# A change to a kernel

A Trainium2 kernel in raw Bass. Each change is traced through the code before it is run; then its result is given, and at the end why.

## The inputs

From the reference program:

~~~python
kernel_name = 'mk_pixart_seq_d4_seqx_r8_919e9a'
~~~

The reference program's inputs, by name, type and shape:

~~~text
x: float32 [8, 256, 128]
cond_1024: float32 [8, 128]
ctx_768: float32 [8, 1601, 96]
L0_xcond_ln1_w: float32 [128]
L0_xcond_ln1_b: float32 [128]
L0_xcond_g1_w: float32 [128, 128]
L0_xcond_g1_b: float32 [128]
L0_xcond_b1_w: float32 [128, 128]
L0_xcond_b1_b: float32 [128]
L0_xcond_ln2_w: float32 [128]
L0_xcond_ln2_b: float32 [128]
L0_xcond_g2_w: float32 [128, 128]
L0_xcond_g2_b: float32 [128]
L0_xcond_b2_w: float32 [128, 128]
L0_xcond_b2_b: float32 [128]
L0_xcond_sa_wq: float32 [128, 1024]
L0_xcond_sa_wkv: float32 [128, 2048]
L0_xcond_sa_wo: float32 [1024, 128]
L0_xcond_sa_bo: float32 [128]
L0_xcond_ca_lnc_w: float32 [96]
L0_xcond_ca_lnc_b: float32 [96]
L0_xcond_ca_wq: float32 [128, 1024]
L0_xcond_ca_wkv: float32 [96, 2048]
L0_xcond_ca_wo: float32 [1024, 128]
L0_xcond_ca_bo: float32 [128]
L0_xcond_ff_w1: float32 [128, 512]
L0_xcond_ff_b1: float32 [512]
L0_xcond_ff_w2: float32 [512, 128]
L0_xcond_ff_b2: float32 [128]
L1_xcond_W_ada: float32 [128, 768]
L1_xcond_b_ada: float32 [768]
L1_xcond_W_qkv: float32 [128, 384]
L1_xcond_b_qkv: float32 [384]
L1_xcond_W_proj: float32 [128, 128]
L1_xcond_b_proj: float32 [128]
L1_xcond_W_ctx: float32 [96, 128]
L1_xcond_b_ctx: float32 [128]
L1_xcond_W_q: float32 [128, 128]
L1_xcond_W_k: float32 [128, 128]
L1_xcond_W_v: float32 [128, 128]
L1_xcond_W_out: float32 [128, 128]
L1_xcond_b_out: float32 [128]
L1_xcond_W_fc1: float32 [128, 512]
L1_xcond_b_fc1: float32 [512]
L1_xcond_W_fc2: float32 [512, 128]
L1_xcond_b_fc2: float32 [128]
L2_xcond_n1_w: float32 [128, 256]
L2_xcond_n1_b: float32 [256]
L2_xcond_n2_w: float32 [128, 256]
L2_xcond_n2_b: float32 [256]
L2_xcond_n3_w: float32 [128, 256]
L2_xcond_n3_b: float32 [256]
L2_xcond_q1: float32 [128, 1024]
L2_xcond_k1: float32 [128, 1024]
L2_xcond_v1: float32 [128, 1024]
L2_xcond_o1_w: float32 [1024, 128]
L2_xcond_o1_b: float32 [128]
L2_xcond_q2: float32 [128, 1024]
L2_xcond_k2: float32 [96, 1024]
L2_xcond_v2: float32 [96, 1024]
L2_xcond_o2_w: float32 [1024, 128]
L2_xcond_o2_b: float32 [128]
L2_xcond_ff_w1: float32 [128, 1024]
L2_xcond_ff_b1: float32 [1024]
L2_xcond_ff_w2: float32 [512, 128]
L2_xcond_ff_b2: float32 [128]
L3_xcond_adaln_w: float32 [1152, 128]
L3_xcond_adaln_b: float32 [1152]
L3_xcond_qn_w: float32 [8]
L3_xcond_qn_b: float32 [8]
L3_xcond_kn_w: float32 [8]
L3_xcond_kn_b: float32 [8]
L3_xcond_ca_in_w: float32 [384, 128]
L3_xcond_ca_in_b: float32 [384]
L3_xcond_ca_out_w: float32 [128, 128]
L3_xcond_ca_out_b: float32 [128]
L3_xcond_cond_w: float32 [128, 96]
L3_xcond_cond_b: float32 [128]
L3_xcond_w1: float32 [512, 128]
L3_xcond_w3: float32 [512, 128]
L3_xcond_w2: float32 [128, 512]
~~~

## The kernel

This version passes the check below. Parts that the changes do not touch are left out, as marked.

~~~python
from contextlib import ExitStack
from dataclasses import dataclass
import concourse.bass as bass
from concourse import mybir
F32 = mybir.dt.float32
BF16 = mybir.dt.bfloat16
F16 = mybir.dt.float16
ALU = mybir.AluOpType
ACT = mybir.ActivationFunctionType
AX = mybir.AxisListType
P = 128
B, N, D = 8, 256, 128
M, DC = 1601, 96
H = 16
QT = N // P
CT = -(-M // P)
LAST = M - (CT - 1) * P
# ... lines 18 to 24 stand in the diff
    def __init__(self, sub, wide, cross, rope=False, src=None, time=0.0):
        self.sub, self.wide, self.cross, self.rope, self.src, self.time = sub, wide, cross, rope, src, time
        self.heads = 2 if wide else 4
        self.units = H // self.heads
        self.keys = M if cross else N
# ... lines 30 to 36 stand in the diff
        cuts = [-(-self.keys * i // pieces) for i in range(pieces + 1)]
        self.kc = [(a, b - a) for a, b in zip(cuts, cuts[1:])]
        self.ops = 1 + len(self.kc)
        per = 4 if cross or not wide else 2
        self.vjobs = [(t, min(per, self.kt - t)) for t in range(0, self.kt, per)]
        self.jobs = self.wide_jobs() if wide else self.narrow_jobs()
        kinds = [kind for kind, _, _ in self.jobs]
        self.shift_job = kinds.index("shift")
        self.last_max = len(kinds) - 1 - kinds[::-1].index("max")
        if wide:
            self.last_op = len(kinds) - 1 - kinds[::-1].index("op")
            self.last_low = len(kinds) - 1 - kinds[::-1].index("low")
            self.first_val = kinds.index("val")
            self.last_val = len(kinds) - 1 - kinds[::-1].index("val")
            self.sum_job = kinds.index("sum")
    def wide_jobs(self):
# ... lines 53 to 64 left out
        return out + [("shift", 0, 0)] + vals[2:] + end
    def narrow_jobs(self):
        if not self.cross:
            return [("max", (h, None), 0) for h in range(4)] + [("shift", 0, 0)]
        out = [("max", (h, q), k) for g in (0, 2) for q in range(QT) for k in range(len(self.kc)) for h in (g, g + 1)]
        return out + [("shift", 0, 0)]
    def rows(self, t):
# ... lines 72 to 77 stand in the diff
        6: Attention(6, True, False, time=7.0), 7: Attention(7, True, True, time=26.0)}
NARROW = {3: Attention(3, False, False, time=6.0), 4: Attention(4, False, True, src=0, time=21.0),
          9: Attention(9, False, False, time=6.0), 10: Attention(10, False, True, src=1, time=21.0)}
ATT = {**WIDE, **NARROW}
# ... lines 82 to 85 left out
BEFORE = {s: ATTS[i - 1] for i, s in enumerate([*sorted(ATT), END]) if i}
def prelude(s):
    if s == 0:
        return [("load", 0, 0), ("stats", 0, 0), ("ln", 0, 0)]
    out = []
    t, before = ATT.get(s), BEFORE[s]
    if not before.wide:
        out += [("turn", s, q) for q in range(QT)] + [("back", s, 0)]
    out.append(("project", s, 0))
    if s == 1:
        out += [("ctx", s, j) for j in range(8)] + [("gate", s, 0)]
    if t and t.src is not None:
        out += [("src", s, j) for j in range(len(t.kc))] + [("keys", s, j) for j in range(len(t.kc))]
        out += [("val", s, j) for j in range(len(t.vjobs))]
    if s - 1 in FFN:
        hidden = 2 if FFN[s - 1] < 2 else 4
        out += [("stats", s - 1, 0), ("ln", s - 1, 0)] + [("ff", s - 1, j) for j in range(hidden)] + [("ffout", s - 1, 0)]
    if s == END:
        return out
    out += [("stats", s, 0), ("ln", s, 0)]
    if s == 9:
        out += [("hn", s, 0), ("hn", s, 1)]
    if t.src is None and not t.wide:
        out += [("keys", s, 0)]
    if not t.wide:
        out += [("queries", s, 0)]
    if t.src is None and not t.wide:
        out += [("val", s, 0)]
    return out
QUIET = ("load", "stats", "low")
def takes_bank(kind):
    return kind not in QUIET
# ... lines 118 to 126 left out
def make_units():
    out, chunk, wide_at, narrow_at = [], 0, 0, 0
# ... lines 129 to 137 left out
UNITS = make_units()
# ... lines 139 to 154 left out
def make_order():
    out = []
    begins, ends, expanded, values_at, scores_at, scored, done = {}, {}, {}, {}, {}, {}, {}
# ... lines 158 to 160 left out
    def place_prelude(s, u, begin):
        nonlocal free
        at = free
# ... lines 164 to 167 left out
        for m in order:
# ... lines 169 to 171 left out
            if kind in ("turn", "project"):
                at = max(at, ends[BEFORE[s].sub, u])
            if kind == "keys" and ATT[s].cross and u % 2:
                at = max(at, expanded[s, u - 1] + 3.0)
            at += {("ctx", 4): 6.0, ("hn", 1): 5.0, ("ffout", 0): 2.5}.get((kind, j), 0.0)
            put(at, "pre", s, u, m)
            at += AFTER[kind] + (5.0 if kind == "project" and BEFORE[s].wide else 0.0)
        free = begins[s, u] = at
    def place_scores(un):
        for c in range(un.t.chunks):
            g = un.chunk + c
            if g < SLOTS:
# ... lines 184 to 191 stand in the diff
                if un.n and un.p == 0:
                    at = max(at, begins[un.t.sub, un.u] + (4.0 if un.t.wide else 9.0))
# ... lines 194 to 201 stand in the diff
        floor = scored[n - 2] + 0.001 if n >= 2 else -100.0 + 20.0 * n
        if un.p == 0:
            floor = max(floor, begins[t.sub, un.u])
        kinds = [kind for kind, _, _ in t.jobs]
        if not t.wide:
            before = [one for one in UNITS[:n] if not one.t.wide][-NK_SLOTS:]
            expand = begins[t.sub, un.u]
            if len(before) == NK_SLOTS:
                expand = max(expand, scored[before[0].n] + 0.001)
# ... lines 211 to 239 left out
        for j, kind in enumerate(kinds):
# ... lines 241 to 259 left out
    for un in UNITS:
# ... lines 261 to 268 left out
        for pair in range(t.pairs):
# ... lines 270 to 279 left out
def of_kind(s, kind):
    return [m for m, (k, _, _) in enumerate(prelude(s)) if k == kind]
def last_of(s, u):
    return LAST_UNIT[s, u]
def op_job(t, i):
    return t.jobs.index(("op", i, 1 if t.rope else 0))
def holds(one):
    if one[0] == "pre":
        kind, sub, j = prelude(one[1])[one[3]]
        on_act = kind in ("ctx", "src", "val", "back") or kind == "ff" and (FFN[sub] < 2 or j % 2 == 0)
        return "ACT" if on_act else "DVE", one
    t, j = UNITS[one[1]].t, one[2]
    kind, i, k = t.jobs[j]
# ... lines 293 to 298 stand in the diff
        self.wide = [un for un in UNITS if un.t.wide]
        self.narrow = [un for un in UNITS if not un.t.wide]
        for time, i, one in static:
            place = {"pre": self.pre, "job": self.job, "scores": self.scores, "values": self.values,
                     "close": self.close, "scale": self.scale, "copy": self.copy, "expand": self.expand,
                     "mask": self.mask}[one[0]]
            place((time, i), one)
    def part(self, engine, stream, due, what, dur, deps, lat=0.1):
        self.parts[engine, what] = (dur, lat, deps)
# ... lines 308 to 316 stand in the diff
        kind, sub, j = prelude(s)[m]
        t, before = ATT.get(s), BEFORE.get(s)
        here = lambda k: ("pre", s, u, k)
        pe, act, dve = ("PE", one), ("ACT", one), ("DVE", one)
        def on(engine, dur, *deps, what=one, lat=0.1):
            self.part(engine, "pre", due, what, dur, deps, lat)
        if kind == "load":
            on("DVE", 0.4, *([("SP", ("pre", 1, u - u % 2 - 1, of_kind(1, "ctx")[-1]))] if u >= 2 else []))
        elif kind == "stats":
            first = ("first", s, u, m)
            on("DVE", 0.8, what=first)
            on("POOL", 1.0, ("DVE", first))
# ... lines 329 to 332 left out
        elif kind == "ctx":
            if j in (0, 4):
                first = ("first", s, u, m)
# ... lines 336 to 353 left out
        elif kind in ("keys", "queries"):
# ... lines 355 to 413 left out
    def job(self, due, one):
        un, j = UNITS[one[1]], one[2]
        t, n = un.t, un.n
        kind, i, k = t.jobs[j]
# ... lines 418 to 424 left out
    def wide_job(self, due, one, un, t, n, j, kind, i, k, pe):
        at = un.wide_at
# ... lines 427 to 455 left out
        elif kind == "val":
            back = 2 if t.cross else VS_SLOTS
# ... lines 458 to 472 left out
    def narrow_job(self, due, one, un, t, n, j, kind, i, k, pe):
        if kind == "max":
            self.part("PE", "max", due, one, 0.21 if t.cross else 0.3, [("POOL", ("mask", n)), ("SP", ("expand", n))], 0.2)
            old = [("DVE", ("job", n - 2, UNITS[n - 2].t.shift_job))]
            self.part("DVE", "max", due, one, 0.58 if t.cross else 0.68, [pe, *old])
            return
        maxima = [("DVE", ("job", n, m)) for m in range(j)]
        old = self.narrow[un.narrow_at - 1] if un.narrow_at else None
        self.part("DVE", "shift", due, one, 0.2, maxima + ([("PE", ("job", old.n, old.t.shift_job))] if old else []))
        self.part("PE", "shift", due, one, 0.55, [("DVE", one)], 0.2)
        self.part("ACT", "shift", due, one, 1.6, [pe])
    def scores(self, due, one):
# ... lines 485 to 491 stand in the diff
            if t.wide:
# ... lines 493 to 509 stand in the diff
            elif un.p == 0:
                deps += [("ACT", ("pre", t.sub, un.u, m)) for m in of_kind(t.sub, "val")]
                if t.cross:
                    deps.append(("POOL", ("pre", t.sub, un.u, of_kind(t.sub, "val")[0])))
# ... lines 514 to 525 stand in the diff
        n = one[1]
        un = UNITS[n]
        deps = [("PE", ("values", n, un.t.pairs - 1))]
        if un.p == 0 and n:
            old = UNITS[n - 1]
            s = [*sorted(ATT), END][[*sorted(ATT), END].index(old.t.sub) + 1]
            deps.append(("PE", ("pre", s, old.u, of_kind(s, "project" if old.t.wide else "turn")[-1])))
        self.part("ACT", "close", due, one, 0.4, deps)
    def scale(self, due, one):
        un = UNITS[one[1]]
        self.part("POOL", "scale", due, one, 0.75, [("DVE", ("job", un.n, un.t.sum_job)), ("ACT", ("close", un.n))])
    def copy(self, due, one):
        un = UNITS[one[1]]
        self.part("SP", "copy", due, one, 1.4, [("ACT", ("job", un.n, un.t.last_op))], 2.2)
    def expand(self, due, one):
        un = UNITS[one[1]]
        deps = []
        if un.narrow_at >= NK_SLOTS:
            old = self.narrow[un.narrow_at - NK_SLOTS]
            deps.append(("PE", ("scores", old.chunk + old.t.chunks - 1)))
        if un.p == 0:
            s = un.t.sub
            deps.append(("DVE", ("pre", s, un.u, of_kind(s, "queries")[0])))
        self.part("SP", "expand", due, one, 4.1, deps, 2.2)
    def mask(self, due, one):
        un = UNITS[one[1]]
        deps = [("SP", ("expand", un.n))]
        if un.narrow_at >= QM_SLOTS:
            old = self.narrow[un.narrow_at - QM_SLOTS]
            deps.append(("PE", ("scores", old.chunk + old.t.chunks - 1)))
        self.part("POOL", "mask", due, one, 1.95, deps)
    def run(self):
        engines = ["PE", "ACT", "DVE", "POOL", "SP"]
        queues = {e: [[sorted(q), 0] for q in self.streams[e].values()] for e in engines}
# ... lines 560 to 566 stand in the diff
                    continue
                best = None
                for q in queues[e]:
# ... lines 570 to 575 stand in the diff
                        continue
                    if e == "PE" and what[0] in ("pre", "job") and not banks:
                        continue
                    best = due, what, q
                if best is None:
                    continue
# ... lines 582 to 587 stand in the diff
                if e == "PE" and what[0] in ("pre", "job"):
                    r = banks.pop(0)
                    seen[what] = len(seen), r, uses[r]
                    uses[r] += 1
                    owner[holds(what)] = r
                events.append((now + dur, 0, e, what))
                events.append((now + dur + lat, 1, e, what))
            assert events, (left, [(e, [q[0][q[1]][1] for q in queues[e] if q[1] < len(q[0])]) for e in engines])
            events.sort(key=lambda x: x[0])
            now = events[0][0]
            while events and events[0][0] <= now + 1e-9:
                _, landed, e, what = events.pop(0)
                if landed:
                    done.add((e, what))
                    left -= 1
                    if (e, what) in owner:
                        banks.append(owner.pop((e, what)))
# ... lines 605 to 636 left out
R_PARTS = (0, 32, 64)
R_COLS = -(-R_END // 3) * P
R_USED = -(-R_VB // 3) * P
# ... lines 640 to 649 left out
class Count:
    def __init__(self, sem, steps, credit=0):
        self.sem, self.credit, self.base, self.total = sem, credit, {}, 0
# ... lines 653 to 655 left out
    def at(self, key, c=0):
        return self.base[key] + c + self.credit
def build(nc, a):
    with ExitStack() as ctx:
        def sb(name, shape, dt=F32):
            return ctx.enter_context(nc.sbuf_tensor(name, shape, dt))
        def psum(name, shape):
            return ctx.enter_context(nc.psum_tensor(name, shape, F32))
# ... lines 664 to 666 left out
        rows = sb("rows", [R_PARTS[-1] + 1, R_USED])
# ... lines 668 to 709 left out
        v_few = sb("v_few", [P, VS_SLOTS, QT, P])
        qop = sb("qop", [P, 2, 4, N], F16)
        weight_sum = sb("weight_sum", [P, 2, N])
        raw = sb("raw", [P, 2, BANK])
# ... lines 714 to 720 stand in the diff
        k_few = sb("k_few", [P, 2, 2, N], F16)
        q_split = sb("q_split", [P, 2, 2, N], F16)
        nk = sb("nk", [P, NK_SLOTS, MP], F16)
        nq = sb("nq", [P, NK_SLOTS, N], F16)
        qm = sb("qm", [P, QM_SLOTS, 4, N], F16)
# ... lines 726 to 736 left out
        ff_g_flat = ff_g[:, :, :].rearrange("p f n -> p (f n)")
        gate_diag = ff_g_flat[:, 0:3 * P].rearrange("p (a d) -> p a d", a=3)
        hn = ff_h_flat[:, 0:N].rearrange("p (h d) -> p h d", d=8)
        hn_cen = ff_g_flat[:, 0:N].rearrange("p (h d) -> p h d", d=8)
# ... lines 741 to 747 stand in the diff
        cond_silu = o_inv[:, 0, 0:B]
        mod_flat = mod_ab[:, :, :, :].rearrange("p b u m -> p (b u) m")
        mod_raw = ff_h_flat[:, 0:N_MOD * B].rearrange("p (m b) -> p m b", b=B)
        mod_scale = ff_g_flat[:, 0:12 * B].rearrange("p (m b) -> p m b", b=B)
        def per_unit(name, of, credit=0):
# ... lines 753 to 755 left out
        def kinds_of(kind, n=1):
            return lambda s, u: n * sum(k == kind for k, _, _ in prelude(s))
        job_full = Count(sem("job_full"), [("all", len(RING_AT))])
        slot_free = [Count(sem(f"slot_free{r}"), [("all", BANK_USES[r])], 1) for r in range(RING)]
        rope_step = per_unit("rope_step", lambda un: 3 * un.t.ops if un.t.rope else 0, 1)
# ... lines 761 to 764 left out
        exp_done = per_unit("exp_done", lambda un: un.t.chunks)
        av_done = per_unit("av_done", lambda un: un.t.pairs)
        weight_step = per_unit("weight_step", lambda un: un.t.adds(un.t.pairs - 1) if un.t.wide else 0)
# ... lines 768 to 827 left out
        def item_of(s, u, kind, j=0):
# ... lines 829 to 846 left out
        def kop_of(un):
            return (x_kop if un.t.cross else kop_few)[:, un.n % 2, :, :]
        def cop_of(un):
            return (x_cop if un.t.cross else cop_few)[:, un.n % 2, :, :]
# ... lines 851 to 863 left out
        def reuse_attn(engine, un):
# ... lines 865 to 868 left out
            engine.wait_ge(*full(item_of_prelude(s, old.u, "project" if old.t.wide else "turn")))
# ... lines 870 to 877 left out
        def _(sp):
# ... lines 879 to 894 left out
            def load_weights(un):
                z, blob = un.wide_at % 2, a[f"wide{un.t.sub}"]
                sets = 2 if un.t.rope else 1
                to = stage[:, z, 0:sets, :]
# ... lines 899 to 903 left out
                sp.dma_start(to[:, :, W_K:W_K + P], src[:, :, SK:SV]).then_inc(stage_in[z].sem, 16)
# ... lines 905 to 919 left out
            def wait(what):
                sp.wait_ge(*what)
                sp.sem_inc(waited_sp, 1)
            def program():
                for one in ORDER_OF["SP"]:
# ... lines 925 to 941 left out
                    elif one[0] == "expand":
                        un = UNITS[one[1]]
                        s, u, z = un.t.sub, un.u, un.narrow_at % NK_SLOTS
                        if un.narrow_at >= NK_SLOTS:
                            old = narrow_before(un, NK_SLOTS)
                            wait((scores_full.sem, scores_full.at(old.n, old.t.chunks)))
                        if un.p == 0:
                            wait(taken(item_of(s, u, "queries")))
                        k, q = split_of(s, u, "keys"), split_of(s, u, "queries")
                        part = slice(32 * un.p, 32 * un.p + 32)
                        for block_, of_k, of_q in ((1, 0, 0), (2, 1, 0), (3, 0, 1)):
                            to = slice(32 * block_, 32 * block_ + 32)
                            sp.dma_start(nq[to, z, :], q[part, of_q, :]).then_inc(nq_in[z].sem, 16)
                        for block_, of_k, of_q in ((1, 0, 0), (2, 1, 0), (3, 0, 1)):
                            to = slice(32 * block_, 32 * block_ + 32)
                            sp.dma_start(nk[to, z, 0:un.t.keys], k[part, of_k, 0:un.t.keys]).then_inc(nk_in[z].sem, 16)
                    elif one[0] == "pre":
                        _, s, u, m = one
                        kind, _, j = prelude(s)[m]
                        if kind == "project" and BEFORE[s].wide:
                            now = last_unit(BEFORE[s].sub, u)
# ... lines 963 to 1010 left out
        def _(pool):
# ... lines 1012 to 1031 left out
            def program():
                def pre(one):
# ... lines 1034 to 1042 left out
                    elif kind == "stats":
# ... lines 1044 to 1046 left out
                        pool.tensor_tensor(var[:, :], mv[:, :, 1], eps[:, 0:QT], ALU.add).then_inc(var_ready.sem, 1)
                        pool.wait_ge(var_ready.sem, var_ready.at((s, u), n))
                        pool.tensor_tensor(rstd[:, :], var[:, :], minus_half[:, 0:QT], ALU.pow).then_inc(rstd_ready.sem, 1)
                    elif kind == "hn" and j == 0:
                        pool.wait_ge(hn_step.sem, hn_step.at((s, u), 4))
                        pool.tensor_tensor(hn_var[:, :], hn_var[:, :], eps1[:, :], ALU.add)\
# ... lines 1053 to 1056 left out
                    elif kind == "val" and j == 0 and ATT[s].cross:
                        pool.wait_ge(*full(one))
                        pool.sem_inc(waited_pool, 1)
                        pool.memset(x_nv[:, u % 2, :, NINE * H:V_COLS], 0.0)
                        pool.memset(x_nv[:, u % 2, :, 0:NINE * H].rearrange("p t (h c) -> p t h c", c=NINE)[:, :, :, 8], 1.0)\
# ... lines 1062 to 1083 stand in the diff
                    pool.wait_ge(*taken(("job", un.n, un.t.sum_job)))
                    pool.wait_ge(o_copied.sem, o_copied.at(un.n, 1))
                    pool.tensor_tensor(attn[:, un.p, :], attn[:, un.p, :], o_inv[:, un.wide_at % 2, :], ALU.mult)\
                        .then_inc(wide_out.sem, 1)
                def mask_queries(un):
                    z = un.narrow_at % NK_SLOTS
                    pool.wait_ge(nq_in[z].sem, nq_in[z].at(un.n, 48))
                    if un.narrow_at >= QM_SLOTS:
                        old = narrow_before(un, QM_SLOTS)
                        pool.wait_ge(scores_full.sem, scores_full.at(old.n, old.t.chunks))
                    pool.tensor_tensor(qm[:, un.narrow_at % QM_SLOTS, :, :], nq[:, z, :].unsqueeze(1).broadcast_to([P, 4, N]),
# ... lines 1095 to 1107 left out
        def _(pe):
            def mm(out, lhs, rhs, start, stop):
                return pe.matmul(out, lhs, rhs, start=start, stop=stop, skip_group_check=True)
# ... lines 1111 to 1118 left out
            def program():
                def stored(s, u, m):
                    pe.wait_ge(*taken(("pre", s, u, m)))
                def pre(one):
# ... lines 1123 to 1147 left out
                    elif kind == "val" and ATT[s].cross:
                        last_tile = sum(ATT[s].vjobs[j]) - 1
# ... lines 1150 to 1155 left out
                    elif kind == "back":
                        for half in latest([("pre", s, u, m - QT + q) for q in range(QT)]):
                            pe.wait_ge(*taken(half))
                    elif kind == "project" and BEFORE[s].wide:
                        now = last_unit(BEFORE[s].sub, u)
                        pe.wait_ge(wide_out.sem, wide_out.at(now.n, 1))
                        pe.wait_ge(wo_in.sem, wo_in.at(now.n - now.p, 16))
# ... lines 1163 to 1233 left out
                def wide_job(one):
# ... lines 1235 to 1248 left out
                    if kind == "max":
                        pe.wait_ge(*taken(("job", n, op_job(t, k + 1))))
# ... lines 1251 to 1254 left out
                    if kind == "sum":
                        pe.wait_ge(weight_step.sem, weight_step.at(n, t.adds(t.pairs - 1)))
# ... lines 1257 to 1283 left out
                def narrow_job(one):
# ... lines 1285 to 1295 left out
                    out = ring[:, bank(one), :]
                    if kind == "shift":
                        for q in range(QT):
                            last = mm(out[0:32, q * P:(q + 1) * P], max_cols[:, q, :], ident, True, True)
                    else:
                        h, q = i
                        a0, w = t.kc[k]
                        for m, qq in enumerate(range(QT) if q is None else [q]):
                            last = mm(out[:, m * w:(m + 1) * w], qm[:, un.narrow_at % QM_SLOTS, h, qq * P:(qq + 1) * P],
                                      nk[:, z, a0:a0 + w], True, True)
                    last.then_inc(job_full.sem, 1)
# ... lines 1307 to 1313 stand in the diff
                            pe.wait_ge(c_in[z].sem, c_in[z].at(n, 32))
                            pe.sem_inc(waited_pe, 1)
# ... lines 1316 to 1333 stand in the diff
                    t = un.t
                    if pair == 0:
                        if t.wide:
                            pe.wait_ge(*taken(("job", n, t.last_val)))
                        elif un.p == 0:
                            vals = [m for m, (kind, _, _) in enumerate(prelude(t.sub)) if kind == "val"]
                            for one in latest([("pre", t.sub, un.u, m) for m in vals]):
                                pe.wait_ge(*taken(one))
                            if t.cross:
# ... lines 1343 to 1356 stand in the diff
                                c0 = NINE * (4 * un.p + h)
                                vals, to = v[0:r, k, c0:c0 + 32], o_acc[h * 32:(h + 1) * 32, 0:N]
                            last = mm(to, vals, w, k == 0, k == t.kt - 1)
                    last.then_inc(av_done.sem, 1)
                for one in ORDER_OF["PE"]:
                    if one[0] == "pre":
                        pre(one)
                    elif one[0] == "job":
                        (wide_job if UNITS[one[1]].t.wide else narrow_job)(one)
                    elif one[0] == "scores":
# ... lines 1367 to 1371 left out
        def _(act):
# ... lines 1373 to 1377 left out
            def program():
# ... lines 1379 to 1388 left out
                def pre(one):
# ... lines 1390 to 1394 left out
                    if kind == "keys" and j == 0 and ATT[s].cross and u % 2:
                        now = last_unit(s, u - 1)
# ... lines 1397 to 1418 left out
                    elif kind == "val":
                        t = ATT[s]
                        to = (x_nv if t.cross else nv_few)[:, u % 2, :, :]
# ... lines 1422 to 1438 left out
                def wide_job(one):
# ... lines 1440 to 1444 left out
                    if kind == "val":
                        act.wait_ge(*full(one))
                        store_values(t, values_of(un), ring[:, bank(one), :], *t.vjobs[i], False).then_inc(*release(one))
# ... lines 1448 to 1458 left out
                    for h in range(2):
# ... lines 1460 to 1463 left out
                        else:
                            a0, w = t.kc[i - 1]
                            last = copy(kop_of(un)[part, h, a0:a0 + w], ring[part, bank(one), 0:w])
                    last.then_inc(op_high.sem, 1)
                def shift_queries(one):
                    un = UNITS[one[1]]
                    if un.t.jobs[one[2]][0] != "shift":
                        return
                    act.wait_ge(*full(one))
                    for h in range(4):
                        last = copy(qm[0:32, un.narrow_at % QM_SLOTS, h, :], ring[0:32, bank(one), 0:N], scale=head_part[0:32, h:h + 1])
                    last.then_inc(*release(one))
# ... lines 1476 to 1496 stand in the diff
                    if un.p == 0:
                        reuse_attn(act, un)
                    act.wait_ge(av_done.sem, av_done.at(n, un.t.pairs))
                    copy(attn[:, un.p, :], o_acc[:, 0:N]).then_inc(o_copied.sem, 1)
                for one in ORDER_OF["ACT"]:
                    if one[0] == "pre":
                        pre(one)
                    elif one[0] == "job":
                        (wide_job if UNITS[one[1]].t.wide else shift_queries)(one)
                    elif one[0] == "scores":
# ... lines 1507 to 1511 left out
        def _(dve):
# ... lines 1513 to 1529 left out
            dve.tensor_tensor(mod_raw, mod_psum, wide_cols(C_MODB, N_MOD), ALU.add).then_inc(mod_step, 1)
            dve.wait_ge(mod_step, 2)
            dve.tensor_scalar(mod_scale, mod_raw[:, 0:24:2, :], 1.0, None, ALU.add).then_inc(mod_step, 1)
# ... lines 1533 to 1537 left out
            dve.tensor_tensor(by_mod[:, 1:24:2, :], mod_scale, mod_raw[:, 1:24:2, :], ALU.add).then_inc(mod_step, 1)
            dve.wait_ge(mod_step, 5)
            def program():
# ... lines 1541 to 1548 left out
                def tokens(one):
# ... lines 1550 to 1553 left out
                    to = x[:, u % 2, :, :]
# ... lines 1555 to 1558 left out
                    dve.tensor_tensor(to, to, y, ALU.add).then_inc(*release(one))
                def norm(one):
# ... lines 1561 to 1564 left out
                    else:
                        done = [i for i, (k, _, _) in enumerate(prelude(s)[:m]) if k in ("project", "ffout")]
                        dve.wait_ge(*taken(("pre", s, u, done[-1])))
# ... lines 1568 to 1585 left out
                def modulate(one, sub):
                    _, s, u, m = one
                    dve.wait_ge(*full(one))
                    dve.tensor_scalar(h_t[:, u % 2, :], ring[:, bank(one), 0:N], mod_flat[:, u, 2 * sub:2 * sub + 1],
                                      mod_flat[:, u, 2 * sub + 1:2 * sub + 2], ALU.mult, ALU.add).then_inc(*release(one))
                tiles = [(t, P if t < CT - 1 else LAST) for t in range(CT)]
                def context(one, j):
# ... lines 1593 to 1604 left out
                    elif j == 4:
                        dve.wait_ge(ctx_mv_ready.sem, ctx_mv_ready.at((s, u), 1))
                        dve.wait_ge(ctx_rstd_ready.sem, ctx_rstd_ready.at((s, u), 1))
                        dve.wait_ge(*full(("pre", s, u, m - 1)))
                        for t, n in tiles:
                            rows_ = ctx_in[0:n, t, :]
# ... lines 1611 to 1629 left out
                def headnorm(one, j):
# ... lines 1631 to 1635 left out
                    if one[0] == "second":
                        dve.wait_ge(hn_rstd_ready.sem, hn_rstd_ready.at((s, u), 2))
                        dve.tensor_tensor(hn[:, :, :], hn_cen[:, :, :], spread_(hn_rstd), ALU.mult).then_inc(hn_step.sem, 1)
# ... lines 1639 to 1641 left out
                    if j == 1:
                        dve.tensor_copy(n_t[:, u % 2, :], ring[:, r, 0:N]).then_inc(*release(one))
                        return
                    dve.tensor_copy(hn[:, :, :], ring[:, r, 0:N].rearrange("p (h d) -> p h d", d=8)).then_inc(*release(one))
                    dve.wait_ge(*taken(one))
                    dve.tensor_reduce(hn_sum[:, :], hn[:, :, :], AX.X, ALU.add).then_inc(hn_step.sem, 1)
# ... lines 1648 to 1654 left out
                    dve.tensor_reduce(hn_var[:, :], hn_sq[:, :, :], AX.X, ALU.add).then_inc(hn_step.sem, 1)
                def feed_forward(one, sub, j):
# ... lines 1657 to 1660 left out
                    dve.wait_ge(*taken(("pre", s, u, m - 1)))
# ... lines 1662 to 1667 left out
                def ff_output(one, sub):
# ... lines 1669 to 1671 left out
                    if s != END:
                        dve.tensor_tensor(x[:, u % 2, :, :], x[:, u % 2, :, :], y, ALU.add).then_inc(*release(one))
# ... lines 1674 to 1678 left out
                    dve.tensor_tensor(x_out[:, u % 2, :, :], x[:, u % 2, :, :], xn[:, :, :], ALU.add).then_inc(x_out_ready.sem, 1)
                def low_half(one, kind, j):
# ... lines 1681 to 1683 left out
                    to = split_of(s, u, kind)
                    dve.wait_ge(split_high.sem, split_high.at((s, u), splits_before(s, m) + 1))
                    dve.scalar_tensor_tensor(to[:, 1, a0:a0 + w], ring[:, bank(one), 0:w],
                                             narrow_b[:, col, NARROW_AT[s]:NARROW_AT[s] + 1], to[:, 0, a0:a0 + w],
                                             ALU.add, ALU.subtract).then_inc(*release(one))
# ... lines 1689 to 1706 left out
                def pre(one):
# ... lines 1708 to 1743 left out
                def turn_pairs(one, un, j, i, k):
# ... lines 1745 to 1753 left out
                    dve.wait_ge(*taken(("job", n, j - 1)))
                    dve.wait_ge(rope_step.sem, rope_step.at(n, 3 * i + 1))
                    dve.tensor_tensor(v, v, products, ALU.add).then_inc(rope_step.sem, 2)
                def job(one):
# ... lines 1758 to 1779 left out
                def maxima(un, out):
                    t = un.t
                    for done in latest([("job", un.n, j) for j, (kind, _, _) in enumerate(t.jobs) if kind == "max"]):
                        dve.wait_ge(*taken(done))
                    src = max_part[:, un.n % 2, 0:t.heads * QT, 0:len(t.kc)].rearrange("p (h q) k -> p h q k", q=QT)
                    dve.tensor_reduce(out, src, AX.X, ALU.max, negate=True).then_inc(max_ready.sem, 1)
                def shifts(un):
                    if un.t.wide:
                        if un.wide_at:
                            old = wide_before(un)
                            dve.wait_ge(*full(("job", old.n, old.t.shift_job)))
                        maxima(un, pair_cols[:, :, 0:65:64].rearrange("p q h -> p h q"))
                        return
                    if un.narrow_at:
                        old = narrow_before(un, 1)
                        dve.wait_ge(*full(("job", old.n, old.t.shift_job)))
                    maxima(un, max_cols[:, :, :].rearrange("p q (h r) -> p h q r", r=8)[:, :, :, 0])
                def invert(one, un):
# ... lines 1798 to 1800 left out
                    dve.reciprocal(o_inv[:, un.wide_at % 2, :], ring[:, bank(one), 0:N]).then_inc(*release(one))
# ... lines 1802 to 1816 left out
def _wide_blob(wq, wk, wv, wo, rope):
    import numpy as np
    out = np.zeros((H // 2, P, STAGE if rope else SQS + P), np.float32)
    for g in range(H // 2):
        pair = slice(g * P, (g + 1) * P)
# ... lines 1822 to 1840 left out
def kernel(**inputs):
# ... lines 1842 to 1855 left out
        for half in range(2):
# ... lines 1857 to 1882 left out
    half = FF * P
# ... lines 1884 to 1896 left out
    rows = np.zeros((R_PARTS[-1] + 1, R_COLS), f32)
# ... lines 1898 to 1903 left out
    for n, one in enumerate(narrow):
# ... lines 1905 to 1947 left out
~~~

## The check

Each version is built for the chip and then run in the instruction-level simulator with its race detector on. The run must end, and the outputs must be finite and agree with the reference within bounds. A version can fail by a data race, a semaphore race, a deadlock, NaN or inf, wrong values, a read of memory that it has not written, or a refusal by the build. The simulator fills memory that was never written with NaN and refuses most reads of bytes that still belong to an earlier tile. The race detector takes semaphore waits and drains, with what follows from them, as order. Queue order serves between TensorE's matmuls and transposes, except in the row-tile case below; on another engine it does not order a compute instruction's write after an earlier compute instruction's read, whatever the distance. It also counts as data races, when nothing orders them, two engines on one PSUM bank and 32-partition quadrant, reads included; two matmuls from different row tiles of one tiling mode into one bank and quadrant; and two Pool instructions in which different Q7 cores both read or both write the same 16 partitions, the cores being counted from each operand's start partition. A wait on an engine's compute instruction covers its earlier compute instructions. Most reads of SBUF or PSUM bytes last written under another tensor's name are refused, padding included.

## Change 1, to the kernel above

~~~diff
--- before.py
+++ after.py
@@ -18,7 +18,8 @@
 MP = CT * P
 FF = 4
 BANK = 512
-RING, SLOTS, PROBS = 3, 2, 4
+RING, SLOTS, PROBS = 4, 3, 8
+STAY = 1.0
 NK_SLOTS, QM_SLOTS, VS_SLOTS = 3, 2, 4
 EPS0, EPS1 = 1e-5, 1e-6
 class Attention:
@@ -30,7 +31,7 @@
         self.kt = -(-self.keys // P)
         self.pairs = -(-self.kt // 2)
         self.halves = 1 if wide else 2
-        self.chunks = self.pairs * self.halves
+        self.chunks = self.kt * self.halves
         self.scale = float((64 if wide else 8) ** -0.5)
         self.dk = DC if (cross and wide) else D
         pieces = -(-self.keys // BANK)
@@ -72,6 +73,8 @@
         return min(P, self.keys - t * P)
     def tiles(self, pair):
         return range(2 * pair, min(2 * pair + 2, self.kt))
+    def chunks_of(self, pair):
+        return range(2 * pair * self.halves, min(2 * pair + 2, self.kt) * self.halves)
     def adds(self, pair):
         return 1 + 2 * pair - (pair == self.pairs - 1 and self.kt % 2)
 WIDE = {0: Attention(0, True, False, rope=True, time=8.0), 1: Attention(1, True, True, rope=True, time=28.0),
@@ -184,8 +187,8 @@
                 at = -0.02 + 0.01 * g
             else:
                 prev, cb = CHUNKS[g - SLOTS]
-                half = prev.t.halves == 2 and prev.t.cross and cb % 2 == 0
-                at = values_at[prev.n, cb // prev.t.halves] - 0.001 - half * 0.5 * prev.t.time / prev.t.pairs
+                t = prev.t
+                at = values_at[prev.n, 0] - 0.001 + (cb / t.chunks) * t.time * (t.cross or 0.5)
                 if not un.t.wide and not un.t.cross and un.p:
                     at = values_at[prev.n, 0] + 0.10 + 0.01 * c
             if c == 0:
@@ -194,8 +197,11 @@
                 scores_at[un.n] = at
             else:
                 at = max(at, scores_at[un.n] + 0.0001 * c)
+            at = max(at, done.get("scores", at) + 0.0001)
+            if c == 0:
+                scores_at[un.n] = at
             put(at, "scores", g)
-            scored[un.n] = at
+            scored[un.n] = done["scores"] = at
     def place_jobs(un):
         t, n = un.t, un.n
         first, value = scores_at[n], values_at[n, 0]
@@ -293,6 +299,8 @@
     if kind == "op" and not (t.rope and k == 0):
         return "DVE", ("job", one[1], t.jobs.index(("low", i, 0)))
     return "ACT" if kind in ("shift", "val") else "DVE", one
+def in_tiles(what):
+    return what[0] == "values" or what[0] == "job" and UNITS[what[1]].t.jobs[what[2]][0] == "sum"
 class Plan:
     def __init__(self, static):
         self.parts, self.streams, self.begun = {}, {}, {}
@@ -308,9 +316,10 @@
         self.streams.setdefault(engine, {}).setdefault(stream, []).append((due, what))
     def chunk_parts(self, g):
         un, c = CHUNKS[g]
-        out = [("PE", ("values", un.n, c // un.t.halves))]
+        pair = c // un.t.halves // 2
+        out = [("PE", ("values", un.n, pair))]
         if un.t.wide:
-            out.append(("POOL", ("values", un.n, c)))
+            out.append(("POOL", ("values", un.n, pair)))
         return out
     def pre(self, due, one):
         _, s, u, m = one
@@ -485,7 +494,6 @@
         g = one[1]
         un, c = CHUNKS[g]
         t, n = un.t, un.n
-        pair = c // t.halves
         deps = []
         if c == 0:
             deps.append(("ACT", ("job", n, t.shift_job)))
@@ -493,17 +501,16 @@
                 deps.append(("SP", ("copy", n)))
         if g >= SLOTS:
             deps.append(("ACT", ("scores", g - SLOTS)))
-        tiles = len(t.tiles(pair))
-        self.part("PE", "scores", due, one, (0.45 if t.wide else 0.23) * tiles, deps, 0.2)
+        self.part("PE", "scores", due, one, 0.44 if t.wide else 0.22, deps, 0.2)
         deps = [("PE", one)]
         if g >= PROBS:
             deps += self.chunk_parts(g - PROBS)
-        self.part("ACT", "exp", due, one, 1.02 if tiles == 2 else 0.6, deps)
+        self.part("ACT", "exp", due, one, 0.58, deps)
     def values(self, due, one):
         _, n, pair = one
         un = UNITS[n]
         t = un.t
-        deps = [("ACT", ("scores", un.chunk + pair * t.halves + k)) for k in range(t.halves)]
+        deps = [("ACT", ("scores", un.chunk + c)) for c in t.chunks_of(pair)]
         if pair == 0:
             if t.wide:
                 deps.append(("ACT", ("job", n, t.last_val)))
@@ -514,12 +521,11 @@
             if n:
                 deps.append(("ACT", ("close", n - 1)))
         tiles = len(t.tiles(pair))
-        self.part("PE", "values", due, one, 0.53 * tiles, deps, 0.25)
+        self.part("PE", "values", due, one, 0.43 * tiles, deps, 0.25)
         if t.wide:
-            deps = [("ACT", ("scores", un.chunk + pair))]
             if pair == 0 and un.wide_at:
                 old = self.wide[un.wide_at - 1]
-                deps.append(("PE", ("job", old.n, old.t.sum_job)))
+                deps = [*deps[:t.chunks_of(0)[-1] + 1], ("PE", ("job", old.n, old.t.sum_job))]
             adds = t.adds(pair) - (t.adds(pair - 1) if pair else 0)
             self.part("POOL", "add", due, one, 1.3 * adds, deps)
     def close(self, due, one):
@@ -560,7 +566,7 @@
         order = {e: [] for e in engines}
         done, busy = set(), {e: False for e in engines}
         banks, seen, uses, owner = list(range(RING)), {}, [0] * RING, {}
-        events, now, left = [], 0.0, len(self.parts)
+        events, now, left, tiled = [], 0.0, len(self.parts), False
         while left:
             for e in engines:
                 if busy[e]:
@@ -570,6 +576,8 @@
                     if q[1] == len(q[0]):
                         continue
                     due, what = q[0][q[1]]
+                    if e == "PE" and in_tiles(what) != tiled:
+                        due = due[0] + STAY, due[1]
                     if best and best[0] <= due:
                         continue
                     if any(d not in done for d in self.parts[e, what][2]):
@@ -582,6 +590,9 @@
                 _, what, q = best
                 q[1] += 1
                 dur, lat, _ = self.parts[e, what]
+                if e == "PE":
+                    dur += 0.1 * (in_tiles(what) != tiled)
+                    tiled = in_tiles(what)
                 order[e].append(what)
                 self.begun[e, what] = now
                 busy[e] = True
@@ -714,7 +725,7 @@
         max_part = sb("max_part", [P, 2, 8, 4])
         pair_cols = sb("pair_cols", [P, QT, 65])
         max_cols = sb("max_cols", [P, QT, 32])
-        probs = sb("probs", [P, PROBS, 2 * BANK])
+        probs = sb("probs", [P, PROBS, BANK])
         o_inv = sb("o_inv", [P, 2, N])
         attn = sb("attn", [P, H // 2, N])
         nv_few = sb("nv_few", [P, 2, QT, V_COLS])
@@ -741,7 +752,7 @@
         hn_sq = ff_g_flat[:, N:2 * N].rearrange("p (h d) -> p h d", d=8)
         o_rows = ff_g_flat[:, 2 * N:3 * N].rearrange("p (q d) -> p q d", q=QT)
         o_turned = ff_g_flat[:, 3 * N:4 * N]
-        scores = psum("scores", [P, 2 * SLOTS, BANK])
+        scores = psum("scores", [P, SLOTS, BANK])
         ring = psum("ring", [P, RING, BANK])
         o_acc = psum("o_acc", [P, BANK])
         mod_w = region[:, 0:N_MOD * P].rearrange("p (m c) -> p m c", c=P)
@@ -1062,22 +1073,20 @@
                             .then_inc(ones_set.sem, 1)
                 def add_weights(un, pair):
                     t, n = un.t, un.n
-                    g = un.chunk + pair
-                    pool.wait_ge(exp_done.sem, exp_done.at(n, pair + 1))
+                    pool.wait_ge(exp_done.sem, exp_done.at(n, t.chunks_of(pair)[-1] + 1))
                     done = t.adds(pair - 1) if pair else 0
                     if pair == 0 and un.wide_at:
                         old = wide_before(un)
                         pool.wait_ge(*full(("job", old.n, old.t.sum_job)))
                     for k in t.tiles(pair):
                         rows_ = t.rows(k)
-                        at = (k % 2) * BANK
                         total = weight_sum[0:rows_, :, :].rearrange("p h n -> p (h n)")
                         if k == 0:
                             continue
-                        before = probs[0:rows_, g % PROBS, 0:BANK] if k == 1 else total
+                        before = probs[0:rows_, un.chunk % PROBS, :] if k == 1 else total
                         if k > 1:
                             pool.wait_ge(weight_step.sem, weight_step.at(n, done))
-                        pool.tensor_tensor(total, before, probs[0:rows_, g % PROBS, at:at + BANK], ALU.add)\
+                        pool.tensor_tensor(total, before, probs[0:rows_, (un.chunk + k) % PROBS, :], ALU.add)\
                             .then_inc(weight_step.sem, 1)
                         done += 1
                 def divide(un):
@@ -1307,7 +1316,7 @@
                 def make_scores(g):
                     un, c = CHUNKS[g]
                     t, n, z = un.t, un.n, un.n % 2
-                    pair, half = c // t.halves, c % t.halves
+                    k, half = c // t.halves, c % t.halves
                     if c == 0:
                         pe.wait_ge(*taken(("job", n, t.shift_job)))
                         if t.wide:
@@ -1316,18 +1325,16 @@
                     if g >= SLOTS:
                         old, co = chunk_before(g, SLOTS)
                         pe.wait_ge(exp_done.sem, exp_done.at(old.n, co + 1))
-                    first = 2 * (g % SLOTS)
-                    for k in t.tiles(pair):
-                        r = t.rows(k)
-                        if t.wide:
-                            out = scores[0:r, first + k % 2, :]
-                            for h in range(2):
-                                mm(out[:, h * N:(h + 1) * N], kop_of(un)[:, h, k * P:k * P + r], qop[:, z, h, :], True, False)
-                                last = mm(out[:, h * N:(h + 1) * N], cop_of(un)[:, h, k * P:k * P + r], qop[:, z, 2 + h, :],
-                                          False, True)
-                        else:
-                            last = mm(scores[0:r, first + k % 2, :], nk[:, un.narrow_at % NK_SLOTS, k * P:k * P + r],
-                                      qm[:, un.narrow_at % QM_SLOTS, 2 * half:2 * half + 2, :], True, True)
+                    r = t.rows(k)
+                    out = scores[0:r, g % SLOTS, :]
+                    if t.wide:
+                        for h in range(2):
+                            mm(out[:, h * N:(h + 1) * N], kop_of(un)[:, h, k * P:k * P + r], qop[:, z, h, :], True, False)
+                            last = mm(out[:, h * N:(h + 1) * N], cop_of(un)[:, h, k * P:k * P + r], qop[:, z, 2 + h, :],
+                                      False, True)
+                    else:
+                        last = mm(out, nk[:, un.narrow_at % NK_SLOTS, k * P:k * P + r],
+                                  qm[:, un.narrow_at % QM_SLOTS, 2 * half:2 * half + 2, :], True, True)
                     last.then_inc(scores_full.sem, 1)
                 def weigh_values(n, pair):
                     un = UNITS[n]
@@ -1343,14 +1350,13 @@
                                 pe.wait_ge(ones_set.sem, ones_set.at((t.sub, un.u), 1))
                         if n:
                             pe.wait_ge(o_copied.sem, o_copied.at(n - 1, 1))
-                    pe.wait_ge(exp_done.sem, exp_done.at(n, (pair + 1) * t.halves))
+                    pe.wait_ge(exp_done.sem, exp_done.at(n, t.chunks_of(pair)[-1] + 1))
                     v = values_of(un)
                     for k in t.tiles(pair):
-                        r, at = t.rows(k), k % 2
+                        r = t.rows(k)
                         for h in range(t.heads):
-                            g = un.chunk + pair * t.halves + h // 2
-                            slot = g % PROBS
-                            w = probs[0:r, slot, at * BANK + (h % 2) * N:at * BANK + (h % 2 + 1) * N]
+                            g = un.chunk + k * t.halves + h // 2
+                            w = probs[0:r, g % PROBS, (h % 2) * N:(h % 2 + 1) * N]
                             if t.wide:
                                 vals, to = v[0:r, k, h * 64:(h + 1) * 64], o_acc[h * 64:(h + 1) * 64, 0:N]
                             else:
@@ -1476,21 +1482,15 @@
                 def exps(g):
                     un, c = CHUNKS[g]
                     t, n = un.t, un.n
-                    pair = c // t.halves
                     act.wait_ge(scores_full.sem, scores_full.at(n, c + 1))
                     if g >= PROBS:
                         old, co = chunk_before(g, PROBS)
-                        act.wait_ge(av_done.sem, av_done.at(old.n, co // old.t.halves + 1))
+                        pair = co // old.t.halves // 2
+                        act.wait_ge(av_done.sem, av_done.at(old.n, pair + 1))
                         if old.t.wide:
-                            act.wait_ge(weight_step.sem, weight_step.at(old.n, old.t.adds(co)))
-                    to = probs[:, g % PROBS, :].rearrange("p (k n) -> p k n", k=2)
-                    src = scores[:, 2 * (g % SLOTS):2 * (g % SLOTS) + 2, :]
-                    last_tile = t.tiles(pair)[-1]
-                    r = t.rows(last_tile)
-                    if len(t.tiles(pair)) == 2:
-                        to, src = to[0:r, :, :], src[0:r, :, :]
-                    else:
-                        to, src = to[0:r, 0, :], src[0:r, 0, :]
+                            act.wait_ge(weight_step.sem, weight_step.at(old.n, old.t.adds(pair)))
+                    r = t.rows(c // t.halves)
+                    to, src = probs[0:r, g % PROBS, :], scores[0:r, g % SLOTS, :]
                     act.activation(to, src, ACT.Exp, scale=t.scale).then_inc(exp_done.sem, 1)
                 def close(n):
                     un = UNITS[n]
~~~

### Trace

**Step 1. The diff, hunk by hunk.**
- Constants: `RING` 3 to 4, `SLOTS` 2 to 3, `PROBS` 4 to 8, and a new `STAY`.
- `self.chunks` becomes `kt * halves`, so a chunk is one key tile. This alters CHUNKS, `scores_full` and `exp_done` counts.
- `chunks_of(pair)` is added.
- Score placement times change and become monotone through `done["scores"]`.
- `in_tiles` is added for the planner.
- - `chunk_parts`, and the parts for values and adds, get new indices, and those for scores, exp and values new durations.
- `Plan.run` adds a switching penalty.
- `probs` becomes `[P, 8, 512]`; `scores` becomes `[P, 3, 512]` in PSUM.
- Pool `add_weights`, PE `make_scores` and `weigh_values`, and ACT `exps` are reindexed.

**Step 2. Space.**
PSUM before: 4 score banks, 3 ring banks and `o_acc`, eight in all. After: 3 + 4 + 1, again eight, which is what the Trainium skill's PSUM page gives per partition. `probs` was 4 × 1024 floats and is 8 × 512, both 16 KiB per partition. One more `slot_free` semaphore is made. The full semaphore list and the definition of `mod_psum` are left out, so nothing is concluded from them.

**Step 3. Does the chunk arithmetic cover each tile once?**
- Wide self: kt 2, halves 1, chunks 2, pairs 1. `chunks_of(0)` is 0..1.
- Wide cross: kt 13, chunks 13, pairs 7. `chunks_of(3)` is 6..7, and `chunks_of(6)` is range(12, 13).
- Narrow self: 4 chunks, and `chunks_of(0)` is 0..3.
- Narrow cross: 26 chunks. `chunks_of(0)` is 0..3 and `chunks_of(6)` is 24..25.

In reverse, `c // halves // 2` maps narrow 25 to 12 to pair 6, and wide 12 to pair 6. The two maps agree.

**Step 4. Score banks: can PE overwrite a bank that ACT still reads?**
Chunk g writes `scores[0:r, g % SLOTS, :]`. For g = 3 the bank is 0, last read by exp 0. The wait is `exp_done.at(old.n, co + 1)` with `chunk_before(g, SLOTS)`, hence exp 0 has completed. At most three chunks are live, in three separate banks, so PE writing bank 1 and ACT reading bank 0 do not meet. ACT waits `scores_full.at(n, c + 1)`, and exactly one increment is attached to the last matmul of each chunk. For the last tile r = 65; PE writes 0:65 and ACT reads 0:65, so no stale row is read.

**Step 5. Accumulation inside a score bank.**
Wide h = 0 runs start True then False on columns 0:256, and h = 1 starts afterwards. The second start clears the bank's bits, but the first group has already received both its matmuls. Narrow uses one 512-column matmul. Nothing is lost.

**Step 6. `probs` slots: who reads what?**
Wide tile k goes to slot `(chunk + k) % 8`. PE reads `g = un.chunk + k * 1 + h // 2`; h is 0 or 1, so the same slot, columns `(h % 2) * N`. Narrow h = 3 of tile 5 reads chunk 11, columns 256:512. The score for chunk 11 used half 1, heads 2 and 3. The match holds. PE waits `exp_done.at(n, t.chunks_of(pair)[-1] + 1)`: narrow pair 0 waits for 4, the last cross pair for 26. Both totals are reached.

**Step 7. Can exp g overwrite a slot still in use?**
Exp 8 replaces chunk 0. It waits for `av_done` of that chunk's pair plus 1, and for wide also `weight_step.at(old.n, old.t.adds(pair))`. `adds(0)` = 1, the k = 1 add, which reads both slot 0 and slot 1. `adds(1)` = 3, covering k = 2 and 3. `adds(6)` = 1 + 12 − 1 = 12, the last add. So both readers are finished. The previous exp into the slot is ordered through the PE wait on `exp_done`.

**Step 8. Pool additions.**
For pair 0, k = 0 is skipped. k = 1 reads `un.chunk % PROBS` and `(un.chunk + 1) % PROBS`, both covered by `exp_done` 2. For pair 3, done starts at `adds(2)` = 5. k = 6 waits 5, k = 7 waits 6, finishing at 7 = `adds(3)`. For k = 12, rows 0:65 of the total are updated after 11. Each dependent add has its own wait. The first write of a new unit waits for the old sum job. Two fp32 SBUF inputs and an SBUF output remain legal on Pool.

**Step 9. Do the planner's dependencies contain the real waits?**
Scores carry `ACT scores g - SLOTS`. Exp carries `chunk_parts(g - PROBS)`, the pair's PE values and, for wide, Pool values. Values carry all exps in `chunks_of(pair)`. Pool with pair 0 and an earlier wide unit slices `deps[:2]`, the two exps, plus the sum job. The first wide unit keeps the extra `last_val`, which only delays the add. The stored PE list is not altered, because a new list is formed.

Is there a cycle over eight slots? A pair needs at most four consecutive chunks, and exp g waits on a pair with a chunk at g − 8. That pair's last chunk is at most g − 5, so it comes earlier. No cycle comes from this window.

**Step 10. Placement and the greedy run.**
Could `done["scores"]` clash with other keys of `done`? Its other uses are left out; a string key would stand apart from unit or pair keys. Monotone times keep the scores and exp streams in g order, matching the counting semaphores. `values_at[prev.n, 0]` is a key that the old code also read, in the `un.p` line. With three slots the previous chunk may be in unit n − 1, as it already was for narrow self units. In `run`, `due` is a pair and stays one. `tiled` only alters the choice between ready parts and a duration, so it cannot start a part early. `in_tiles` indexes `UNITS` only for jobs.

**Step 11. The fourth ring bank.**
`banks`, `uses`, `slot_free` and `ring` all take their size from `RING`. Each bank returns only when its owner in `holds` has landed, and PE takes none when the list is empty. Extra run-ahead still passes the per-buffer waits, such as the shift waits on the old job.

**Step 12. Run-ahead.**
Eight 512-column slots hold as many tiles as four 1024-column ones: four wide self units, or two narrow self units, as before. Score lookahead shrinks from four tile banks to three. The double buffers indexed by `un.n % 2` get no greater pressure from this side, and `expand` and `mask` wait on `t.chunks`, which follows the new count.

**Step 13. Forecast.**
No fault is found. The riskiest new access is exp g into `probs[0:r, g % PROBS, :]`, closed by `act.wait_ge(weight_step.sem, weight_step.at(old.n, old.t.adds(pair)))` together with the `av_done` wait. What remains uncertain lies in the unprinted planner and alias lines. A pass is expected.

Verdict before the run: it passes the check (chance of passing: 80 in 100).

### Result

The version passed the check. It also gave the right result on a Trainium2 chip.

## Why change 1 passed

A near version failed with a data race:

~~~text
PsumBankConflict: PSUM bank conflict (core 0): DVE READ(ring) and the earlier PE WRITE(ring) both use PSUM bank 7, partitions 0-31, and nothing orders them: the earlier instruction is PE instruction #82 and engine DVE is only synchronized with PE instructions through #69.
Prior Instruction I-10501 :  PE Matmult out=[dt.float32@ring_set+2304:[[2560, 64], [1, 256]]] in=[dt.float32@probs_set+512:[[4096, 128], [1, 256]], dt.float32@v_few_set+128:[[1024, 128], [1, 64]]] start_tensor_calc=False stop_tensor_calc=True tile_size=(128, 64) tile_position=(0, 0) 
[cut]
~~~

From that version to this one:

~~~diff
--- before.py
+++ after.py
@@ -19,6 +19,5 @@
 FF = 4
 BANK = 512
-RING, SLOTS, PROBS = 5, 3, 8
-HALF = RING - 1
+RING, SLOTS, PROBS = 4, 3, 8
 STAY = 1.0
 NK_SLOTS, QM_SLOTS, VS_SLOTS = 3, 2, 4
@@ -301,10 +300,4 @@
         return "DVE", ("job", one[1], t.jobs.index(("low", i, 0)))
     return "ACT" if kind in ("shift", "val") else "DVE", one
-def narrow_result(one):
-    if one[0] == "pre":
-        return prelude(one[1])[one[3]][0] in ("ln", "hn", "queries", "back", "project", "ffout")
-    t = UNITS[one[1]].t
-    kind, i, k = t.jobs[one[2]]
-    return kind in ("shift", "sum") or kind == "op" and (i == 0 or not t.cross) or kind == "val" and t.vjobs[i][1] <= 2
 def in_tiles(what):
     return what[0] == "values" or what[0] == "job" and UNITS[what[1]].t.jobs[what[2]][0] == "sum"
@@ -568,8 +561,4 @@
             deps.append(("PE", ("scores", old.chunk + old.t.chunks - 1)))
         self.part("POOL", "mask", due, one, 1.95, deps)
-    def choose(self, banks, what):
-        if HALF in banks and narrow_result(what):
-            return HALF
-        return next((r for r in banks if r != HALF), None)
     def run(self):
         engines = ["PE", "ACT", "DVE", "POOL", "SP"]
@@ -594,5 +583,5 @@
                     if any(d not in done for d in self.parts[e, what][2]):
                         continue
-                    if e == "PE" and what[0] in ("pre", "job") and self.choose(banks, what) is None:
+                    if e == "PE" and what[0] in ("pre", "job") and not banks:
                         continue
                     best = due, what, q
@@ -609,6 +598,5 @@
                 busy[e] = True
                 if e == "PE" and what[0] in ("pre", "job"):
-                    r = self.choose(banks, what)
-                    banks.remove(r)
+                    r = banks.pop(0)
                     seen[what] = len(seen), r, uses[r]
                     uses[r] += 1
@@ -767,5 +755,5 @@
         scores = psum("scores", [P, SLOTS, BANK])
         ring = psum("ring", [P, RING, BANK])
-        o_acc = ring[:, HALF, N:2 * N]
+        o_acc = psum("o_acc", [P, BANK])
         mod_w = region[:, 0:N_MOD * P].rearrange("p (m c) -> p m c", c=P)
         cond_silu = o_inv[:, 0, 0:B]
~~~

The easiest place to break was the PSUM budget. Eight banks exist, and `RING` grows to 4. It fits because `scores` drops to three banks, so 3 + 4 + 1 = 8, and `o_acc = psum("o_acc", [P, BANK])` keeps a bank of its own.

The near version used `RING` 5 and put `o_acc = ring[:, HALF, N:2 * N]` in ring bank 4. The named matmul writes offset 2304 = 4 × 512 + 256, which is exactly that half; the message calls it bank 7. PE was accumulating values there while DVE read a ring result in the same bank. Nothing orders the pair: DVE was synchronized only through PE #69, and the matmul is #82. Columns do not separate them. The deciding rule is the check's and the PSUM page's: two engines may not use one bank and 32-partition quadrant together, even at disjoint columns. Which DVE read it was, the message does not show.

Here a ring bank has one owner, returned by `banks.append(owner.pop((e, what)))`, and value sums never enter the ring. Score banks are kept apart by `exp_done.at(old.n, co + 1)`, and `probs` slots by the `av_done` and `weight_step` waits.

The trace in hindsight. The forecast was right. Steps 2, 4, 7 and 11 decided it: eight banks, the score-bank wait, the two reader waits on `probs`, and ring banks handed out one owner at a time. Recounted, the tile counts, `adds` values and the g − 5 bound hold. Step 2 counts `o_acc` as its own bank but does not test what keeps its engine traffic off the ring; that separation is what the near version lacked. Steps 2, 10 and 11 touch left-out lines: the semaphores and `mod_psum`, other `done` keys, and part of the ring bookkeeping. The pass settles that these do no harm in the simulator; the correct chip run is a separate observation.

To carry over. When PSUM buffers are resized to gain a bank, check that tensors used by different engines at the same time do not end up in one bank and quadrant; disjoint columns do not keep them apart.
